# A change to a kernel

A Trainium2 kernel in raw Bass. Each change is traced through the code before it is run; then its result is given, and at the end why.

## The inputs

From the reference program:

~~~python
kernel_name = 'mk_perceiver_d1_seqx_r2_09b28c'
~~~

The reference program's inputs, by name, type and shape:

~~~text
x: float32 [8, 128, 512]
ctx_1024: float32 [8, 2048, 512]
L0_xattn_Wq: float32 [512, 512]
L0_xattn_Wk: float32 [512, 512]
L0_xattn_Wv: float32 [512, 512]
L0_xattn_Wo: float32 [512, 512]
L0_xattn_bo: float32 [512]
L0_attn_wq: float32 [512, 1024]
L0_attn_wk_down: float32 [512, 64]
L0_attn_wv_down: float32 [512, 64]
L0_attn_wk_up: float32 [32, 128]
L0_attn_wv_up: float32 [32, 128]
L0_attn_wo: float32 [1024, 512]
L0_ffn_Wg: float32 [512, 8]
L0_ffn_Wu: float32 [8, 512, 1024]
L0_ffn_Wd: float32 [8, 1024, 512]
L0_ffn_W1: float32 [512, 1024]
L0_ffn_W2: float32 [1024, 512]
~~~

## The kernel

This version passes the check below. Parts that the changes do not touch are left out, as marked.

~~~python
from contextlib import ExitStack
import concourse.bass as bass
from concourse import mybir
F32 = mybir.dt.float32
F32R = mybir.dt.float32r
U32 = mybir.dt.uint32
ALU = mybir.AluOpType
ACT = mybir.ActivationFunctionType
AX_X = mybir.AxisListType.X
P = 128
EPS = 1e-5
B, T, D = 8, 128, 512
M = 2048
XH, XD = 8, 64
SH, SKV, SD, LAT = 8, 2, 128, 32
REP = SH // SKV
E, F = 8, 1024
MAX_TILES = B * T // P + (2 * B * T - E) // P + E
DC = D // P
PAIRS = XH // 2
QT = 512
NQ = M // QT
MT = M // P
X_SCALE = XD ** -0.5
S_SCALE = SD ** -0.5
AHEAD = 1
def cross_attention(nc, x_ap, ctx_ap, wq_ap, wk_ap, wv_ap, q_dram, o_dram, rows_dram):
    with ExitStack() as ctx:
        def sb(name, shape, dt):
            return ctx.enter_context(nc.sbuf_tensor(name, shape, dt))
        def sem(name):
            return ctx.enter_context(nc.semaphore(name))
# ... lines 33 to 41 left out
        probs = sb("probs", [P, 2, M], F32)
        pT = sb("pT", [P, 2, MT, P], F32)
        on = sb("on", [P, PAIRS, P], F32)
        ident = sb("ident", [P, P], F32)
        one = sb("one", [P, 1], F32)
        zero = sb("zero", [P, D], F32)
        mhalf = sb("mhalf", [P, 1], F32)
        spread = sb("spread", [P, XH, XD], F32)
# ... lines 50 to 62 left out
        ps_s = ctx.enter_context(nc.psum_tensor("ps_s", [P, 4, 512], F32))
        ps_t = ctx.enter_context(nc.psum_tensor("ps_t", [P, 3, 4, P], F32))
        ps_o = ctx.enter_context(nc.psum_tensor("ps_o", [P, PAIRS, P], F32))
# ... lines 66 to 71 left out
        zeroed = sem("zeroed")
# ... lines 73 to 81 left out
        raw_in = [sem("raw_in0"), sem("raw_in1")]
        hi_done = sem("hi_done")
# ... lines 84 to 103 left out
        HB = B // 2
        HT = HB * T
        NW = 2 * DC // 2
        LB = NQ * DC // 2
        GQ = PAIRS + QT // P
        GB = NQ * GQ
        block = ctx.enter_context(nc.Block())
        @block.sync
        def _(sp):
            sp.dma_start(x_all[:, 0:HB], x_ap[0:HB].rearrange("b t d -> t b d")).then_inc(x_in[0], 16)
            sp.dma_start(wq, wq_ap.rearrange("(c p) n -> p c n", p=P)).then_inc(wq_in, 16)
            for n in range(NW):
                w_ap, c = (wk_ap, wv_ap)[n // 2], 2 * (n % 2)
                if n >= 2:
                    sp.wait_ge(split_done, n - 1)
                sp.dma_start(stage[:, n % 2], w_ap[c * P:(c + 2) * P, :].rearrange("(c p) n -> p c n", p=P)) \
                    .then_inc(raw_in[n % 2], 16)
            sp.wait_ge(zero_ok, 1)
            for n in range(B * T // P, MAX_TILES + 1):
                sp.dma_start(rows_dram[n], zero[:, :]).then_inc(zeroed, 16)
            with sp.Fori(0, B) as b:
                for k in range(LB):
                    sp.wait_ge(split_done, b * LB + (NW + k - 1))
                    sp.dma_start(stage[:, k % 2],
                                 ctx_ap[bass.ds(b, 1), k // 2, :, 2 * (k % 2):2 * (k % 2) + 2, :]
                                 .rearrange("o p c m -> (o p) c m")).then_inc(raw_in[k % 2], 16)
            sp.wait_ge(zeroed, 16 * (MAX_TILES + 1 - B * T // P))
        @block.gpsimd
        def _(pool):
            for count in (s_done, exp_done, pT_even, pT_odd, r_copied, on_done, o_stored):
                pool.sem_inc(count, AHEAD)
            pool.memset(zero[:, :], 0.0).then_inc(zero_ok, 1)
            pool.memset(one[:, :], 1.0).then_inc(ident_ok, 1)
            pool.memset(mhalf[:, :], -0.5).then_inc(ident_ok, 1)
            pool.memset(ident[:, :], 0.0).then_inc(ident_ok, 1)
            pool.wait_ge(ident_ok, 3)
            pool.affine_select(out=ident[:, :], in_=ident[:, :], compare_op=ALU.not_equal, fill=1.0, base=0,
                               pattern=[[-1, P]], channel_multiplier=1).then_inc(ident_ok, 1)
            pool.wait_ge(ident_ok, 4)
            def split(hi, lo, slot, loads, before):
                pool.wait_ge(raw_in[slot], loads)
                nc.gpsimd.tensor_tensor(hi, stage[:, slot], one[:, 0:1].unsqueeze(2).broadcast_to([P, 2, QT]),
                                        ALU.mult).then_inc(hi_done, 1)
                pool.wait_ge(hi_done, before + 1)
                nc.gpsimd.tensor_tensor(lo, stage[:, slot], hi, ALU.subtract).then_inc(split_done, 1)
            for half in range(2):
                pool.wait_ge(bn_done, (2 * HB + 1) * (half + 1))
                seqs = slice(half * HB, (half + 1) * HB)
                nc.gpsimd.tensor_tensor(rstd[:, seqs], rstd[:, seqs], mhalf[:, :].broadcast_to([P, HB]), ALU.pow) \
                    .then_inc(rstd_done, 1)
            for n in range(NW):
                w, c = (wk, wv)[n // 2], 2 * (n % 2)
                split(w[:, 0, c:c + 2, :], w[:, 1, c:c + 2, :], n % 2, 16 * (n // 2 + 1), n)
            with pool.Fori(0, B) as b:
                for k in range(LB):
                    g, c = k // 2, 2 * (k % 2)
                    if c == 0:
                        pool.wait_ge(proj_done, b * GB + GQ * (g + 1))
                    split(ctx_h[:, g % 2, c:c + 2, :], ctx_l[:, g % 2, c:c + 2, :], k % 2,
                          b * (16 * LB // 2) + 16 * (NW // 2 + k // 2 + 1), b * LB + (NW + k))
# ... lines 164 to 397 left out
def self_attention(nc, x_ap, bo_ap, wxo_ap, wq_ap, wkd_ap, wvd_ap, wku_ap, wvu_ap, wo_ap, wg_ap, up_ap, down_ap,
                   o_dram, rows_dram, x2, xn3, logits, wu, wd, w_loaded):
    with ExitStack() as ctx:
        def sb(name, shape, dt=F32):
            return ctx.enter_context(nc.sbuf_tensor(name, shape, dt))
        def sem(name):
            return ctx.enter_context(nc.semaphore(name))
# ... lines 405 to 412 left out
        ident = sb("ident2", [P, P])
# ... lines 414 to 432 left out
        banks = [ctx.enter_context(nc.psum_tensor(f"bank{i}", [P, 512], F32)) for i in range(8)]
        HOLDS = (("lat", "v"), ("qa", "kT"), ("qb",), ("sc0",), ("sc1",), ("pT0", "y0"), ("pT1", "y1"), ("wo",))
# ... lines 435 to 437 left out
        def place(name, s):
            for par in range(2):
                if name == f"out{par}":
                    return OUT[par], s
                if name == f"xT{par}":
                    return XT[par], s
                if name == f"x3T{par}":
                    return X3T[par], s + (B // 2 + B * len(HOLDS[X3T[par]]))
                if name == f"lg{par}":
                    return LG[par], s + B * len(HOLDS[LG[par]])
            i = next(i for i, names in enumerate(HOLDS) if name in names)
            before = B // 2 if i in OUT + XT else 0
            return i, s * len(HOLDS[i]) + (before + HOLDS[i].index(name))
        def bank(name):
            return banks[place(name, 0)[0]][:, :]
        def await_filled(eng, name, s):
            i, n = place(name, s)
            eng.wait_ge(filled[i], n + 1)
# ... lines 456 to 469 left out
        consts = sem("consts")
# ... lines 471 to 481 left out
        block = ctx.enter_context(nc.Block())
        @block.sync
        def _(sp):
            sp.dma_start(wxo[:, :, :], wxo_ap.rearrange("(c p) n -> p c n", p=P)).then_inc(wxo_in, 16)
            sp.dma_start(bo[:, :], bo_ap.rearrange("(a n) -> a n", a=1).broadcast_to([P, D])).then_inc(bo_in, 16)
            for i, ap in enumerate((wkd_ap, wvd_ap)):
                sp.dma_start(wdown[:, :, 2 * LAT * i:2 * LAT * (i + 1)], ap.rearrange("(c p) n -> p c n", p=P)) \
                    .then_inc(wkv_in, 16)
            sp.wait_ge(wup_zero, 1)
            for i in range(4):
                sp.dma_start(wup[LAT * i:LAT * (i + 1), i, :], (wku_ap, wvu_ap)[i // 2]).then_inc(wkv_in, 16)
            sp.dma_start(wq[:, :, :], wq_ap.rearrange("(c p) n -> p c n", p=P)).then_inc(wq_in, 16)
            for w, ap in ((wo, wo_ap), (wg, wg_ap)):
                sp.dma_start(w[:, :, :], ap.rearrange("(c p) n -> p c n", p=P)).then_inc(wo_in, 16)
            for s in range(2):
                sp.dma_start(wu[:, s], up_ap[s].rearrange("(c p) n -> p c n", p=P)).then_inc(w_loaded[s], 16)
                sp.dma_start(wd[:, s], down_ap[s].rearrange("(c p) n -> p c n", p=P)).then_inc(w_loaded[s], 16)
            sp.wait_ge(xn_done, 2 * B)
            sp.dma_start(rows_dram[0:B].rearrange("s t d -> t s d"), xn3[:, :, :]).then_inc(xn3_stored, 16)
            sp.wait_ge(xn3_stored, 16)
            for s in range(2):
                sp.wait_ge(w_loaded[s], 32)
        @block.gpsimd
        def _(pool):
            for count in copied:
                pool.sem_inc(count, AHEAD)
            pool.memset(mhalf[:, :], -0.5).then_inc(consts, 1)
            pool.memset(ident[:, :], 0.0).then_inc(consts, 1)
            pool.memset(mask[:, :], 0.0).then_inc(consts, 1)
            pool.wait_ge(bo_in, 16)
            pool.wait_ge(x_got, 16)
            for s in range(B):
                nc.gpsimd.tensor_tensor(x2[:, s, :], x2[:, s, :], bo[:, :], ALU.add).then_inc(xb_done, 1)
                if s == 0:
                    pool.wait_ge(consts, 3)
                    pool.memset(wup[:, :, :], 0.0).then_inc(wup_zero, 1)
                    pool.affine_select(out=ident[:, :], in_=ident[:, :], compare_op=ALU.not_equal, fill=1.0, base=0,
                                       pattern=[[-1, P]], channel_multiplier=1).then_inc(consts, 1)
                    pool.affine_select(out=mask[:, :], in_=mask[:, :], compare_op=ALU.is_ge, fill=-3.0e38, base=0,
                                       pattern=[[-1, P]], channel_multiplier=1).then_inc(consts, 1)
                pool.wait_ge(var_done, s + 1)
                nc.gpsimd.tensor_tensor(rstd[:, s % 2, :], rstd[:, s % 2, :], mhalf[:, :], ALU.pow) \
                    .then_inc(rstd_done, 1)
            with pool.Fori(0, B) as s:
                pool.wait_ge(var_done, s + (B + 1))
                nc.gpsimd.tensor_tensor(rstd[:, 0, :], rstd[:, 0, :], mhalf[:, :], ALU.pow).then_inc(rstd_done, 1)
        @block.tensor
        def _(pe):
            def accumulate(out, pieces):
                for c, (w, m) in enumerate(pieces):
                    mm = nc.tensor.matmul(out, w, m, start=(c == 0), stop=(c == len(pieces) - 1))
                return mm
# ... lines 534 to 659 left out
        def _(dve):
# ... lines 661 to 682 left out
            LN = 2
            FRONT, BACK = 2, 4
# ... lines 685 to 731 left out
            for s in range(B):
                name = f"lg{s % 2}"
                await_filled(dve, name, s // 2)
                nc.vector.tensor_copy(logits[:, s, :], bank(name)[:, 0:E]).then_inc(copied[place(name, 0)[0]], 1)
def experts(nc, up_ap, down_ap, out_ap, rows_dram, x2, xn3, logits, wu, wd, w_loaded):
    with ExitStack() as ctx:
        def sb(name, shape, dt=F32):
            return ctx.enter_context(nc.sbuf_tensor(name, shape, dt))
        def sem(name):
            return ctx.enter_context(nc.semaphore(name))
        FC = F // P
        NT = B * T // P
        ident = sb("ident3", [P, P])
        before = sb("before", [P, P])
        ones = sb("ones3", [P, P])
        row = sb("row", [P, D])
        rowT = sb("rowT", [P, DC, P])
        gT = sb("gT", [P, FC, P])
        y = sb("y", [P, D])
        picked = sb("picked", [P, 2, NT, D])
        hold = sb("hold3", [P, 1])
        iota = sb("iota", [P, E])
        thr = sb("thr", [P, NT - 1])
        probs = sb("probs3", [P, NT, E])
        lmax = sb("lmax", [P, NT])
        den = sb("den", [P, NT])
        rden = sb("rden3", [P, NT])
        top = sb("top", [P, NT, 8])
        index = sb("index", [P, NT, 8], U32)
        index_f = sb("index_f", [P, NT, 2])
        weight = sb("weight", [P, NT, 2])
        hit = sb("hit", [P, 2, NT, E])
        both = sb("both", [P, NT, E])
        rank = sb("rank", [P, NT, E])
        earlier = sb("earlier", [P, NT + 1, E])
        full = sb("full", [P, E, NT - 1])
        n_tiles = sb("n_tiles", [P, E])
        first = sb("first", [P, E + 1])
        first_i = sb("first_i", [P, E + 1], U32)
        slot = sb("slot", [P, 2, NT])
        slot_i = sb("slot_i", [P, 2, NT], U32)
        up_ps = ctx.enter_context(nc.psum_tensor("up_ps", [P, 2, 4, P], F32))
        down_ps = ctx.enter_context(nc.psum_tensor("down_ps", [P, D], F32))
        rowT_ps = ctx.enter_context(nc.psum_tensor("rowT_ps", [P, DC, P], F32))
        rank_ps = ctx.enter_context(nc.psum_tensor("rank_ps", [P, NT, E], F32, ))
        total_ps = ctx.enter_context(nc.psum_tensor("total_ps", [P, 512], F32))
        consts = sem("consts3")
        route = sem("route")
        e_done = sem("e_done")
        hits_done = sem("hits_done")
        counted = sem("counted")
        slots_done = sem("slots_done")
        firsts_done = sem("firsts_done")
        rows_sent = sem("rows_sent")
        row_in = sem("row_in")
        rowT_done = sem("rowT_done")
        rowT_copied = sem("rowT_copied")
        up_done = sem("up_done")
        gelu_done = sem("gelu_done")
        down_done = sem("down_done")
        y_copied = sem("y_copied")
        y_stored = sem("y_stored")
        got = [sem(f"got{t}") for t in range(NT)]
        mixed = sem("mixed")
        out_stored = sem("out_stored")
        block = ctx.enter_context(nc.Block())
        def bounds(eng, e):
            lo = eng.value_load(first_i[0:1, bass.ds(e, 1)], min_val=NT, max_val=MAX_TILES)
            hi = eng.value_load(first_i[0:1, bass.ds(e + 1, 1)], min_val=NT + 1, max_val=MAX_TILES)
            return lo, hi
        @block.sync
        def _(sp):
            def load_weights(s, par, done):
                sp.wait_ge(down_done, done)
                sp.dma_start(wu[:, par], up_ap[bass.ds(s, 1)].rearrange("o (c p) n -> p (o c) n", p=P)) \
                    .then_inc(w_loaded[par], 16)
                sp.dma_start(wd[:, par], down_ap[bass.ds(s, 1)].rearrange("o (c p) n -> p (o c) n", p=P)) \
                    .then_inc(w_loaded[par], 16)
            def store_tiles(e):
                with sp.Fori(*bounds(sp, e)) as t:
                    sp.wait_ge(y_copied, t + (AHEAD + 1))
                    sp.dma_start(rows_dram[bass.ds(t, 1)].rearrange("o p d -> (o p) d"), y[:, :]).then_inc(y_stored, 16)
            sp.wait_ge(firsts_done, 1)
            with sp.Fori(0, E // 2 - 1) as j:
                for k in range(2):
                    done = sp.value_load(first_i[0:1, bass.ds(j * 2 + k, 1)], min_val=NT, max_val=MAX_TILES)
                    load_weights(j * 2 + (k + 2), k, done)
                    store_tiles(j * 2 + k)
            done = sp.value_load(first_i[0:1, E - 2:E - 1], min_val=NT, max_val=MAX_TILES)
            load_weights(E, 0, done)
            for e in (E - 2, E - 1):
                store_tiles(e)
            for t in range(NT):
                sp.wait_ge(mixed, 2 * (t + 1))
                sp.dma_start(out_ap[t], x2[:, t, :]).then_inc(out_stored, 16)
            sp.wait_ge(out_stored, 16 * NT)
        @block.gpsimd
        def _(pool):
# ... lines 830 to 843 left out
            pool.wait_ge(slots_done, 1)
# ... lines 845 to 850 left out
            pool.wait_ge(firsts_done, 1)
            pool.wait_ge(rows_sent, 16 * 2 * NT)
            end = pool.value_load(first_i[0:1, E:E + 1], min_val=NT, max_val=MAX_TILES)
            pool.wait_ge(y_stored, end * 16)
            nc.gpsimd.tensor_tensor(hold[:, :], hold[:, :], hold[:, :], ALU.add)
            for t in range(NT):
                for k in range(2):
                    pool.indirect_dma_start(
                        out=picked[:, k, t, :], out_offset=None,
# ... lines 860 to 862 left out
        def _(pe):
            def turn(n):
                pe.wait_ge(row_in, n * 16 + 16)
                pe.wait_ge(rowT_copied, n + AHEAD)
                for c in range(DC):
                    mm = nc.tensor.transpose(rowT_ps[:, c, :], row[:, c * P:(c + 1) * P], ident[:, :])
                mm.then_inc(rowT_done, 1)
            def tile(t, par):
                pe.wait_ge(rowT_copied, t + (AHEAD + 1))
                for n in range(2):
                    pe.wait_ge(gelu_done, t * 2 + (n + 1 - 2 + 2 * AHEAD))
                    for i in range(4):
                        f = 4 * n + i
                        for c in range(DC):
                            mm = nc.tensor.matmul(up_ps[:, n, i, :], wu[:, par, c, f * P:(f + 1) * P], rowT[:, c, :],
                                                  start=(c == 0), stop=(c == DC - 1))
                    mm.then_inc(up_done, 1)
                turn(t + 1)
                pe.wait_ge(y_copied, t + AHEAD)
                for f in range(FC):
                    if f % 4 == 0:
                        pe.wait_ge(gelu_done, t * 2 + (f // 4 + 1 + AHEAD))
                    mm = nc.tensor.matmul(down_ps[:, :], gT[:, f, :], wd[:, par, f, :],
                                          start=(f == 0), stop=(f == FC - 1))
                mm.then_inc(down_done, 1)
            pe.wait_ge(consts, 8)
            turn(0)
            tile(0, 0)
            pe.wait_ge(hits_done, 1)
            nc.tensor.matmul(rank_ps[:, :, :], before[:, :], both[:, :, :], start=True, stop=True)
            nc.tensor.matmul(total_ps[:, 0:NT * E], ones[:, :], both[:, :, :], start=True, stop=True) \
                .then_inc(counted, 1)
            with pe.Fori(1, NT) as t:
                tile(t, 0)
            pe.wait_ge(firsts_done, 1)
            with pe.Fori(0, E // 2) as j:
                for k in range(2):
                    with pe.Fori(*bounds(pe, j * 2 + k)) as t:
                        pe.wait_ge(w_loaded[1 - k], j * 32 + (32 + 32 * k))
                        tile(t, 1 - k)
        @block.scalar
        def _(act):
            def load_row(n):
                act.dma_start(row[:, :], rows_dram[bass.ds(n, 1)].rearrange("o p d -> (o p) d")).then_inc(row_in, 16)
            def tile(t, before_load=None):
                act.wait_ge(rowT_done, t + 1)
                if before_load:
                    before_load()
                load_row(t + 1)
                for n in range(2):
                    act.wait_ge(up_done, t * 2 + (n + 1))
                    nc.scalar.activation(gT[:, 4 * n:4 * n + 4, :], up_ps[:, n], ACT.Gelu).then_inc(gelu_done, 1)
            act.sem_inc(gelu_done, AHEAD)
            act.dma_start(row[:, :], rows_dram[0]).then_inc(row_in, 16)
            act.wait_ge(route, 2)
            nc.scalar.activation(probs[:, :, :], probs[:, :, :], ACT.Exp).then_inc(e_done, 1)
            with act.Fori(0, NT - 1) as t:
                tile(t)
            tile(NT - 1, lambda: act.wait_ge(rows_sent, 16 * 2 * NT))
            act.wait_ge(firsts_done, 1)
            with act.Fori(0, E) as e:
                with act.Fori(*bounds(act, e)) as t:
                    tile(t)
            act.wait_ge(row_in, 16)
        @block.vector
        def _(dve):
            steps = [0]
            def link(ins):
                steps[0] += 1
                ins.then_inc(route, 1)
                dve.wait_ge(route, steps[0])
            def copy_rowT(n):
                dve.wait_ge(rowT_done, n + 1)
                nc.vector.tensor_copy(rowT[:, :, :], rowT_ps[:, :, :]).then_inc(rowT_copied, 1)
            def add_shared(t):
                dve.wait_ge(down_done, t + 1)
                x2t = x2[:, bass.ds(t, 1), :].rearrange("p o d -> p (o d)")
                nc.vector.tensor_tensor(x2t, down_ps[:, :], x2t, ALU.add).then_inc(y_copied, 1)
            def spread(ap):
                return ap.unsqueeze(2).broadcast_to([P, NT, E])
            dve.sem_inc(rowT_copied, AHEAD)
            dve.sem_inc(y_copied, AHEAD)
            copy_rowT(0)
            link(nc.vector.tensor_reduce(lmax[:, :], logits[:, :, :], AX_X, ALU.max))
            link(nc.vector.tensor_tensor(probs[:, :, :], logits[:, :, :], spread(lmax[:, :]), ALU.subtract))
            dve.wait_ge(e_done, 1)
            link(nc.vector.tensor_reduce(den[:, :], probs[:, :, :], AX_X, ALU.add))
            link(nc.vector.reciprocal(rden[:, :], den[:, :]))
            link(nc.vector.tensor_tensor(probs[:, :, :], probs[:, :, :], spread(rden[:, :]), ALU.mult))
            for t in range(NT):
                last = nc.vector.max(top[:, t, :], probs[:, t, :])
            link(last)
            for t in range(NT):
                last = nc.vector.max_index(index[:, t, :], top[:, t, :], probs[:, t, :])
            link(last)
            link(nc.vector.tensor_copy(index_f[:, :, :], index[:, :, 0:2]))
            dve.wait_ge(consts, 8)
            for k in range(2):
                link(nc.vector.tensor_tensor(hit[:, k], iota[:, :].unsqueeze(1).broadcast_to([P, NT, E]),
                                             index_f[:, :, k:k + 1].broadcast_to([P, NT, E]), ALU.is_equal))
            nc.vector.tensor_tensor(both[:, :, :], hit[:, 0], hit[:, 1], ALU.add).then_inc(hits_done, 1)
            link(nc.vector.tensor_tensor(den[:, :], top[:, :, 0], top[:, :, 1], ALU.add))
            link(nc.vector.reciprocal(rden[:, :], den[:, :]))
            link(nc.vector.tensor_tensor(weight[:, :, :], top[:, :, 0:2], rden[:, :].unsqueeze(2)
                                         .broadcast_to([P, NT, 2]), ALU.mult))
            link(nc.vector.memset(earlier[:, 0, :], 0.0))
            link(nc.vector.memset(first[:, 0:1], float(NT)))
            copy_rowT(1)
            add_shared(0)
            dve.wait_ge(counted, 1)
            for t in range(NT):
                link(nc.vector.tensor_tensor(earlier[:, t + 1, :], total_ps[:, t * E:(t + 1) * E], earlier[:, t, :],
                                             ALU.add))
            link(nc.vector.tensor_tensor(full[:, :, :], earlier[:, NT, :].unsqueeze(2).broadcast_to([P, E, NT - 1]),
                                         thr[:, :].unsqueeze(1).broadcast_to([P, E, NT - 1]), ALU.is_gt))
            link(nc.vector.tensor_reduce(n_tiles[:, :], full[:, :, :], AX_X, ALU.add))
            for e in range(E):
                link(nc.vector.tensor_scalar(first[:, e + 1:e + 2], n_tiles[:, e:e + 1], first[:, e:e + 1], 1.0,
                                             ALU.add, ALU.add))
            nc.vector.tensor_copy(first_i[:, :], first[:, :]).then_inc(firsts_done, 1)
            link(nc.vector.tensor_tensor(rank[:, :, :], rank_ps[:, :, :], earlier[:, 0:NT, :], ALU.add))
            link(nc.vector.scalar_tensor_tensor(out=rank[:, :, :], in0=first[:, 0:E].unsqueeze(1)
                                                .broadcast_to([P, NT, E]), scalar=float(P), in1=rank[:, :, :],
                                                op0=ALU.mult, op1=ALU.add))
            for k in range(2):
                link(nc.vector.tensor_tensor(hit[:, k], hit[:, k], rank[:, :, :], ALU.mult))
                link(nc.vector.tensor_reduce(slot[:, k, :], hit[:, k], AX_X, ALU.add))
            nc.vector.tensor_copy(slot_i[:, :, :], slot[:, :, :]).then_inc(slots_done, 1)
            with dve.Fori(1, NT) as t:
                copy_rowT(t + 1)
                add_shared(t)
            dve.wait_ge(firsts_done, 1)
            with dve.Fori(0, E) as e:
                with dve.Fori(*bounds(dve, e)) as t:
                    copy_rowT(t + 1)
                    dve.wait_ge(down_done, t + 1)
                    dve.wait_ge(y_stored, t * 16)
                    nc.vector.tensor_copy(y[:, :], down_ps[:, :]).then_inc(y_copied, 1)
            for t in range(NT):
                dve.wait_ge(got[t], 32)
                for k in range(2):
                    nc.vector.scalar_tensor_tensor(out=x2[:, t, :], in0=picked[:, k, t, :], scalar=weight[:, t, k:k + 1],
                                                   in1=x2[:, t, :], op0=ALU.mult, op1=ALU.add).then_inc(mixed, 1)
                    if k == 0:
                        dve.wait_ge(mixed, 2 * t + 1)
def perceiver_block(nc, x, ctx_t, xq, xk, xv, xo, xbo, sq, skd, svd, sku, svu, so, gate, up, down, out):
    q_dram = nc.dram_tensor("q_scratch", (2, PAIRS, P, B * T), F32, kind="Internal").ap()
    o_dram = nc.dram_tensor("o_scratch", (B, P, PAIRS, T), F32, kind="Internal").ap()
    rows_dram = nc.dram_tensor("rows_scratch", (MAX_TILES + 1, P, D), F32, kind="Internal").ap()
    cross_attention(nc, x, ctx_t, xq, xk, xv, q_dram, o_dram, rows_dram)
    with ExitStack() as ctx:
        x2 = ctx.enter_context(nc.sbuf_tensor("x2", [P, B, D], F32))
        xn3 = ctx.enter_context(nc.sbuf_tensor("xn3", [P, B, D], F32))
        logits = ctx.enter_context(nc.sbuf_tensor("logits", [P, B, E], F32))
        wu = ctx.enter_context(nc.sbuf_tensor("wu", [P, 2, DC, F], F32))
        wd = ctx.enter_context(nc.sbuf_tensor("wd", [P, 2, F // P, D], F32))
        w_loaded = [ctx.enter_context(nc.semaphore(f"w_loaded{i}")) for i in range(2)]
        self_attention(nc, x, xbo, xo, sq, skd, svd, sku, svu, so, gate, up, down, o_dram, rows_dram,
                       x2, xn3, logits, wu, wd, w_loaded)
        experts(nc, up, down, out, rows_dram, x2, xn3, logits, wu, wd, w_loaded)
def kernel(**inputs):
# ... lines 1024 to 1040 left out
    for name, v in laid:
        v = _np.ascontiguousarray(v)
        arrays[f"in_{name}_dram"] = v
        args.append(nc.dram_tensor(f"in_{name}_dram", v.shape, _mybir.dt.from_np(v.dtype), kind="ExternalInput").ap())
    args.append(nc.dram_tensor("out_0_dram", (B, T, D), _mybir.dt.float32, kind="ExternalOutput").ap())
# ... lines 1046 to 1049 left out
~~~

## The check

Each version is built for the chip and then run in the instruction-level simulator with its race detector on. The run must end, and the outputs must be finite and agree with the reference within bounds. A version can fail by a data race, a semaphore race, a deadlock, NaN or inf, wrong values, a read of memory that it has not written, or a refusal by the build. The simulator fills memory that was never written with NaN and refuses most reads of bytes that still belong to an earlier tile. The race detector takes semaphore waits and drains, with what follows from them, as order. Queue order serves between TensorE's matmuls and transposes, except in the row-tile case below; on another engine it does not order a compute instruction's write after an earlier compute instruction's read, whatever the distance. It also counts as data races, when nothing orders them, two engines on one PSUM bank and 32-partition quadrant, reads included; two matmuls from different row tiles of one tiling mode into one bank and quadrant; and two Pool instructions in which different Q7 cores both read or both write the same 16 partitions, the cores being counted from each operand's start partition. A wait on an engine's compute instruction covers its earlier compute instructions. Most reads of SBUF or PSUM bytes last written under another tensor's name are refused, padding included.

## Change 1, to the kernel above

~~~diff
--- before.py
+++ after.py
@@ -24,6 +24,19 @@
 X_SCALE = XD ** -0.5
 S_SCALE = SD ** -0.5
 AHEAD = 1
+CH = 8
+def weight_chunk(up, down, i):
+    if i < DC:
+        return up[:, i, :]
+    return down[:, 2 * (i - DC):2 * (i - DC) + 2, :].rearrange("p f n -> p (f n)")
+def weight_source(up_ap, down_ap, i):
+    if i < DC:
+        return up_ap[i * P:(i + 1) * P, :]
+    return down_ap[2 * (i - DC) * P:2 * (i - DC + 1) * P, :].rearrange("(f p) n -> p f n", p=P)
+def raw_chunk(raw_u, raw_d, i):
+    if i < DC:
+        return raw_u[:, i, :]
+    return raw_d[:, 2 * (i - DC):2 * (i - DC) + 2, :]
 def cross_attention(nc, x_ap, ctx_ap, wq_ap, wk_ap, wv_ap, q_dram, o_dram, rows_dram):
     with ExitStack() as ctx:
         def sb(name, shape, dt):
@@ -119,7 +132,7 @@
                 sp.dma_start(stage[:, n % 2], w_ap[c * P:(c + 2) * P, :].rearrange("(c p) n -> p c n", p=P)) \
                     .then_inc(raw_in[n % 2], 16)
             sp.wait_ge(zero_ok, 1)
-            for n in range(B * T // P, MAX_TILES + 1):
+            for n in range(B * T // P, MAX_TILES + 2):
                 sp.dma_start(rows_dram[n], zero[:, :]).then_inc(zeroed, 16)
             with sp.Fori(0, B) as b:
                 for k in range(LB):
@@ -127,7 +140,7 @@
                     sp.dma_start(stage[:, k % 2],
                                  ctx_ap[bass.ds(b, 1), k // 2, :, 2 * (k % 2):2 * (k % 2) + 2, :]
                                  .rearrange("o p c m -> (o p) c m")).then_inc(raw_in[k % 2], 16)
-            sp.wait_ge(zeroed, 16 * (MAX_TILES + 1 - B * T // P))
+            sp.wait_ge(zeroed, 16 * (MAX_TILES + 2 - B * T // P))
         @block.gpsimd
         def _(pool):
             for count in (s_done, exp_done, pT_even, pT_odd, r_copied, on_done, o_stored):
@@ -396,7 +409,7 @@
                 dve.wait_ge(r_copied, b + (AHEAD + 1))
                 nc.vector.tensor_tensor(on[:, :, :], ps_o[:, :, :], on[:, :, :], ALU.mult).then_inc(on_done, 1)
 def self_attention(nc, x_ap, bo_ap, wxo_ap, wq_ap, wkd_ap, wvd_ap, wku_ap, wvu_ap, wo_ap, wg_ap, up_ap, down_ap,
-                   o_dram, rows_dram, x2, xn3, logits, wu, wd, w_loaded):
+                   o_dram, rows_dram, x2, xn3, logits, raw_u, raw_d, hu, hd, raw_in, hi_done, one):
     with ExitStack() as ctx:
         def sb(name, shape, dt=F32):
             return ctx.enter_context(nc.sbuf_tensor(name, shape, dt))
@@ -479,6 +492,7 @@
         exp_done = sem("exp_done2")
         p_done = sem("p_done")
         xn3_stored = sem("xn3_stored")
+        one_set = sem("one_set")
         block = ctx.enter_context(nc.Block())
         @block.sync
         def _(sp):
@@ -493,14 +507,14 @@
             sp.dma_start(wq[:, :, :], wq_ap.rearrange("(c p) n -> p c n", p=P)).then_inc(wq_in, 16)
             for w, ap in ((wo, wo_ap), (wg, wg_ap)):
                 sp.dma_start(w[:, :, :], ap.rearrange("(c p) n -> p c n", p=P)).then_inc(wo_in, 16)
-            for s in range(2):
-                sp.dma_start(wu[:, s], up_ap[s].rearrange("(c p) n -> p c n", p=P)).then_inc(w_loaded[s], 16)
-                sp.dma_start(wd[:, s], down_ap[s].rearrange("(c p) n -> p c n", p=P)).then_inc(w_loaded[s], 16)
+            for i in range(CH):
+                sp.dma_start(raw_chunk(raw_u, raw_d, i), weight_source(up_ap[0], down_ap[0], i)) \
+                    .then_inc(raw_in[i], 16)
             sp.wait_ge(xn_done, 2 * B)
             sp.dma_start(rows_dram[0:B].rearrange("s t d -> t s d"), xn3[:, :, :]).then_inc(xn3_stored, 16)
             sp.wait_ge(xn3_stored, 16)
-            for s in range(2):
-                sp.wait_ge(w_loaded[s], 32)
+            for i in range(CH):
+                sp.wait_ge(raw_in[i], 16)
         @block.gpsimd
         def _(pool):
             for count in copied:
@@ -508,6 +522,7 @@
             pool.memset(mhalf[:, :], -0.5).then_inc(consts, 1)
             pool.memset(ident[:, :], 0.0).then_inc(consts, 1)
             pool.memset(mask[:, :], 0.0).then_inc(consts, 1)
+            pool.memset(one[:, :], 1.0).then_inc(one_set, 1)
             pool.wait_ge(bo_in, 16)
             pool.wait_ge(x_got, 16)
             for s in range(B):
@@ -522,9 +537,14 @@
                 pool.wait_ge(var_done, s + 1)
                 nc.gpsimd.tensor_tensor(rstd[:, s % 2, :], rstd[:, s % 2, :], mhalf[:, :], ALU.pow) \
                     .then_inc(rstd_done, 1)
-            with pool.Fori(0, B) as s:
+            pool.wait_ge(one_set, 1)
+            for s in range(B):
                 pool.wait_ge(var_done, s + (B + 1))
                 nc.gpsimd.tensor_tensor(rstd[:, 0, :], rstd[:, 0, :], mhalf[:, :], ALU.pow).then_inc(rstd_done, 1)
+                if s < CH:
+                    pool.wait_ge(raw_in[s], 16)
+                    nc.gpsimd.tensor_tensor(weight_chunk(hu, hd, s), weight_chunk(raw_u, raw_d, s),
+                                            one[:, 0:1].broadcast_to([P, F]), ALU.mult).then_inc(hi_done, 1)
         @block.tensor
         def _(pe):
             def accumulate(out, pieces):
@@ -733,7 +753,7 @@
                 name = f"lg{s % 2}"
                 await_filled(dve, name, s // 2)
                 nc.vector.tensor_copy(logits[:, s, :], bank(name)[:, 0:E]).then_inc(copied[place(name, 0)[0]], 1)
-def experts(nc, up_ap, down_ap, out_ap, rows_dram, x2, xn3, logits, wu, wd, w_loaded):
+def experts(nc, up_ap, down_ap, out_ap, rows_dram, x2, xn3, logits, raw_u, raw_d, hu0, hd0, raw_in, hi_done, one):
     with ExitStack() as ctx:
         def sb(name, shape, dt=F32):
             return ctx.enter_context(nc.sbuf_tensor(name, shape, dt))
@@ -741,14 +761,23 @@
             return ctx.enter_context(nc.semaphore(name))
         FC = F // P
         NT = B * T // P
+        NH = F // 512
+        hu = [hu0, sb("hu1", [P, DC, F], F32R)]
+        hd = [hd0, sb("hd1", [P, FC, D], F32R)]
+        lu = sb("lu", [P, DC, F], F32R)
+        ld = sb("ld", [P, FC, D], F32R)
         ident = sb("ident3", [P, P])
         before = sb("before", [P, P])
         ones = sb("ones3", [P, P])
         row = sb("row", [P, D])
-        rowT = sb("rowT", [P, DC, P])
-        gT = sb("gT", [P, FC, P])
+        rowT_h = sb("rowT_h", [P, DC, P], F32R)
+        rowT_l = sb("rowT_l", [P, DC, P], F32R)
+        g = sb("g", [P, NH, 512])
+        gT_h = sb("gT_h", [P, FC, P], F32R)
+        gT_l = sb("gT_l", [P, FC, P], F32R)
         y = sb("y", [P, D])
-        picked = sb("picked", [P, 2, NT, D])
+        second = sb("second", [P, NT, D])
+        picked = [xn3, second]
         hold = sb("hold3", [P, 1])
         iota = sb("iota", [P, E])
         thr = sb("thr", [P, NT - 1])
@@ -770,7 +799,8 @@
         first_i = sb("first_i", [P, E + 1], U32)
         slot = sb("slot", [P, 2, NT])
         slot_i = sb("slot_i", [P, 2, NT], U32)
-        up_ps = ctx.enter_context(nc.psum_tensor("up_ps", [P, 2, 4, P], F32))
+        up_ps = ctx.enter_context(nc.psum_tensor("up_ps", [P, NH, 512], F32))
+        gT_ps = ctx.enter_context(nc.psum_tensor("gT_ps", [P, NH, 4, P], F32))
         down_ps = ctx.enter_context(nc.psum_tensor("down_ps", [P, D], F32))
         rowT_ps = ctx.enter_context(nc.psum_tensor("rowT_ps", [P, DC, P], F32))
         rank_ps = ctx.enter_context(nc.psum_tensor("rank_ps", [P, NT, E], F32, ))
@@ -785,10 +815,15 @@
         rows_sent = sem("rows_sent")
         row_in = sem("row_in")
         rowT_done = sem("rowT_done")
-        rowT_copied = sem("rowT_copied")
+        rowTh_done = sem("rowTh_done")
+        rowTl_done = sem("rowTl_done")
         up_done = sem("up_done")
         gelu_done = sem("gelu_done")
+        gT_done = sem("gT_done")
+        gTh_done = sem("gTh_done")
+        gTl_done = sem("gTl_done")
         down_done = sem("down_done")
+        lo_done = sem("lo_done")
         y_copied = sem("y_copied")
         y_stored = sem("y_stored")
         got = [sem(f"got{t}") for t in range(NT)]
@@ -801,25 +836,20 @@
             return lo, hi
         @block.sync
         def _(sp):
-            def load_weights(s, par, done):
-                sp.wait_ge(down_done, done)
-                sp.dma_start(wu[:, par], up_ap[bass.ds(s, 1)].rearrange("o (c p) n -> p (o c) n", p=P)) \
-                    .then_inc(w_loaded[par], 16)
-                sp.dma_start(wd[:, par], down_ap[bass.ds(s, 1)].rearrange("o (c p) n -> p (o c) n", p=P)) \
-                    .then_inc(w_loaded[par], 16)
+            def load_raw(s):
+                for i in range(CH):
+                    sp.wait_ge(lo_done, CH * (s - 1) + i + 1)
+                    sp.dma_start(raw_chunk(raw_u, raw_d, i), weight_source(up_ap[s], down_ap[s], i)) \
+                        .then_inc(raw_in[i], 16)
             def store_tiles(e):
                 with sp.Fori(*bounds(sp, e)) as t:
                     sp.wait_ge(y_copied, t + (AHEAD + 1))
                     sp.dma_start(rows_dram[bass.ds(t, 1)].rearrange("o p d -> (o p) d"), y[:, :]).then_inc(y_stored, 16)
+            load_raw(1)
             sp.wait_ge(firsts_done, 1)
-            with sp.Fori(0, E // 2 - 1) as j:
-                for k in range(2):
-                    done = sp.value_load(first_i[0:1, bass.ds(j * 2 + k, 1)], min_val=NT, max_val=MAX_TILES)
-                    load_weights(j * 2 + (k + 2), k, done)
-                    store_tiles(j * 2 + k)
-            done = sp.value_load(first_i[0:1, E - 2:E - 1], min_val=NT, max_val=MAX_TILES)
-            load_weights(E, 0, done)
-            for e in (E - 2, E - 1):
+            for e in range(E):
+                if e + 2 <= E:
+                    load_raw(e + 2)
                 store_tiles(e)
             for t in range(NT):
                 sp.wait_ge(mixed, 2 * (t + 1))
@@ -841,6 +871,11 @@
                                pattern=[[-1, P]], channel_multiplier=1).then_inc(consts, 1)
             pool.affine_select(out=before[:, :], in_=before[:, :], compare_op=ALU.is_ge, fill=1.0, base=0,
                                pattern=[[-1, P]], channel_multiplier=1).then_inc(consts, 1)
+            def round_weights(s):
+                for i in range(CH):
+                    pool.wait_ge(raw_in[i], 16 * (s + 1))
+                    nc.gpsimd.tensor_tensor(weight_chunk(hu[s % 2], hd[s % 2], i), weight_chunk(raw_u, raw_d, i),
+                                            one[:, 0:1].broadcast_to([P, F]), ALU.mult).then_inc(hi_done, 1)
             pool.wait_ge(slots_done, 1)
             for t in range(NT):
                 for k in range(2):
@@ -848,82 +883,126 @@
                         out=rows_dram.rearrange("n p d -> (n p) d"),
                         out_offset=bass.IndirectOffsetOnAxis(ap=slot_i[:, k, t:t + 1], axis=0),
                         in_=xn3[:, t, :], in_offset=None).then_inc(rows_sent, 16)
+            round_weights(1)
             pool.wait_ge(firsts_done, 1)
+            for s in range(2, E + 1):
+                if s == 2:
+                    pool.wait_ge(down_done, NT)
+                else:
+                    pool.wait_ge(down_done, pool.value_load(first_i[0:1, s - 2:s - 1], min_val=NT, max_val=MAX_TILES))
+                round_weights(s)
             pool.wait_ge(rows_sent, 16 * 2 * NT)
             end = pool.value_load(first_i[0:1, E:E + 1], min_val=NT, max_val=MAX_TILES)
+            pool.wait_ge(row_in, end * 16 + 32)
             pool.wait_ge(y_stored, end * 16)
             nc.gpsimd.tensor_tensor(hold[:, :], hold[:, :], hold[:, :], ALU.add)
             for t in range(NT):
                 for k in range(2):
                     pool.indirect_dma_start(
-                        out=picked[:, k, t, :], out_offset=None,
+                        out=picked[k][:, t, :], out_offset=None,
                         in_=rows_dram.rearrange("n p d -> (n p) d"),
                         in_offset=bass.IndirectOffsetOnAxis(ap=slot_i[:, k, t:t + 1], axis=0)).then_inc(got[t], 16)
         @block.tensor
         def _(pe):
             def turn(n):
                 pe.wait_ge(row_in, n * 16 + 16)
-                pe.wait_ge(rowT_copied, n + AHEAD)
+                pe.wait_ge(rowTh_done, n + AHEAD)
+                pe.wait_ge(rowTl_done, n + AHEAD)
                 for c in range(DC):
                     mm = nc.tensor.transpose(rowT_ps[:, c, :], row[:, c * P:(c + 1) * P], ident[:, :])
                 mm.then_inc(rowT_done, 1)
-            def tile(t, par):
-                pe.wait_ge(rowT_copied, t + (AHEAD + 1))
-                for n in range(2):
-                    pe.wait_ge(gelu_done, t * 2 + (n + 1 - 2 + 2 * AHEAD))
-                    for i in range(4):
-                        f = 4 * n + i
-                        for c in range(DC):
-                            mm = nc.tensor.matmul(up_ps[:, n, i, :], wu[:, par, c, f * P:(f + 1) * P], rowT[:, c, :],
-                                                  start=(c == 0), stop=(c == DC - 1))
+            def turn_hidden(t, n):
+                pe.wait_ge(gelu_done, t * 2 + (n + 1))
+                pe.wait_ge(gTl_done, t * 2 + (n + 2 * AHEAD - 1))
+                for i in range(4):
+                    mm = nc.tensor.transpose(gT_ps[:, n, i, :], g[:, n, i * P:(i + 1) * P], ident[:, :])
+                mm.then_inc(gT_done, 1)
+            def tile(t, par, chunks):
+                wu, wd = hu[par], hd[par]
+                pe.wait_ge(hi_done, chunks + DC)
+                for n in range(NH):
+                    cols = slice(n * 512, (n + 1) * 512)
+                    if n == 0:
+                        pe.wait_ge(rowTh_done, t + (AHEAD + 1))
+                    for c in range(DC):
+                        nc.tensor.matmul(up_ps[:, n, :], rowT_h[:, c, :], wu[:, c, cols], start=(c == 0), stop=False)
+                    if n == 0:
+                        pe.wait_ge(rowTl_done, t + (AHEAD + 1))
+                    for c in range(DC):
+                        nc.tensor.matmul(up_ps[:, n, :], rowT_l[:, c, :], wu[:, c, cols], start=False, stop=False)
+                for n in range(NH):
+                    cols = slice(n * 512, (n + 1) * 512)
+                    for c in range(DC):
+                        if n == 0:
+                            pe.wait_ge(lo_done, chunks + (c + 1))
+                        mm = nc.tensor.matmul(up_ps[:, n, :], rowT_h[:, c, :], lu[:, c, cols], start=False,
+                                              stop=(c == DC - 1))
                     mm.then_inc(up_done, 1)
+                turn_hidden(t, 0)
                 turn(t + 1)
+                turn_hidden(t, 1)
+                pe.wait_ge(hi_done, chunks + CH)
                 pe.wait_ge(y_copied, t + AHEAD)
                 for f in range(FC):
                     if f % 4 == 0:
-                        pe.wait_ge(gelu_done, t * 2 + (f // 4 + 1 + AHEAD))
-                    mm = nc.tensor.matmul(down_ps[:, :], gT[:, f, :], wd[:, par, f, :],
-                                          start=(f == 0), stop=(f == FC - 1))
+                        pe.wait_ge(gTh_done, t * 2 + (f // 4 + 1))
+                    nc.tensor.matmul(down_ps[:, :], gT_h[:, f, :], wd[:, f, :], start=(f == 0), stop=False)
+                for f in range(FC):
+                    if f % 4 == 0:
+                        pe.wait_ge(gTl_done, t * 2 + (f // 4 + 2 * AHEAD + 1))
+                    nc.tensor.matmul(down_ps[:, :], gT_l[:, f, :], wd[:, f, :], start=False, stop=False)
+                for f in range(FC):
+                    if f % 2 == 0:
+                        pe.wait_ge(lo_done, chunks + (DC + f // 2 + 1))
+                    mm = nc.tensor.matmul(down_ps[:, :], gT_h[:, f, :], ld[:, f, :], start=False, stop=(f == FC - 1))
                 mm.then_inc(down_done, 1)
             pe.wait_ge(consts, 8)
             turn(0)
-            tile(0, 0)
+            tile(0, 0, 0)
+            tile(1, 0, 0)
             pe.wait_ge(hits_done, 1)
             nc.tensor.matmul(rank_ps[:, :, :], before[:, :], both[:, :, :], start=True, stop=True)
             nc.tensor.matmul(total_ps[:, 0:NT * E], ones[:, :], both[:, :, :], start=True, stop=True) \
                 .then_inc(counted, 1)
-            with pe.Fori(1, NT) as t:
-                tile(t, 0)
+            with pe.Fori(2, NT) as t:
+                tile(t, 0, 0)
             pe.wait_ge(firsts_done, 1)
             with pe.Fori(0, E // 2) as j:
                 for k in range(2):
                     with pe.Fori(*bounds(pe, j * 2 + k)) as t:
-                        pe.wait_ge(w_loaded[1 - k], j * 32 + (32 + 32 * k))
-                        tile(t, 1 - k)
+                        tile(t, 1 - k, j * (2 * CH) + CH * (k + 1))
         @block.scalar
         def _(act):
             def load_row(n):
                 act.dma_start(row[:, :], rows_dram[bass.ds(n, 1)].rearrange("o p d -> (o p) d")).then_inc(row_in, 16)
+            def round_row(n):
+                act.wait_ge(rowT_done, n + 1)
+                nc.scalar.activation(rowT_h[:, :, :], rowT_ps[:, :, :], ACT.Copy).then_inc(rowTh_done, 1)
             def tile(t, before_load=None):
-                act.wait_ge(rowT_done, t + 1)
+                for n in range(NH):
+                    act.wait_ge(up_done, t * 2 + (n + 1))
+                    nc.scalar.activation(g[:, n, :], up_ps[:, n, :], ACT.Gelu).then_inc(gelu_done, 1)
+                for n in range(NH):
+                    act.wait_ge(gT_done, t * 2 + (n + 1))
+                    nc.scalar.activation(gT_h[:, 4 * n:4 * n + 4, :], gT_ps[:, n], ACT.Copy).then_inc(gTh_done, 1)
+                round_row(t + 1)
                 if before_load:
                     before_load()
-                load_row(t + 1)
-                for n in range(2):
-                    act.wait_ge(up_done, t * 2 + (n + 1))
-                    nc.scalar.activation(gT[:, 4 * n:4 * n + 4, :], up_ps[:, n], ACT.Gelu).then_inc(gelu_done, 1)
-            act.sem_inc(gelu_done, AHEAD)
+                load_row(t + 2)
+            act.sem_inc(rowTh_done, AHEAD)
             act.dma_start(row[:, :], rows_dram[0]).then_inc(row_in, 16)
+            round_row(0)
+            load_row(1)
             act.wait_ge(route, 2)
             nc.scalar.activation(probs[:, :, :], probs[:, :, :], ACT.Exp).then_inc(e_done, 1)
-            with act.Fori(0, NT - 1) as t:
+            with act.Fori(0, NT - 2) as t:
                 tile(t)
-            tile(NT - 1, lambda: act.wait_ge(rows_sent, 16 * 2 * NT))
+            tile(NT - 2, lambda: act.wait_ge(rows_sent, 16 * 2 * NT))
+            tile(NT - 1)
             act.wait_ge(firsts_done, 1)
             with act.Fori(0, E) as e:
                 with act.Fori(*bounds(act, e)) as t:
                     tile(t)
-            act.wait_ge(row_in, 16)
         @block.vector
         def _(dve):
             steps = [0]
@@ -931,20 +1010,36 @@
                 steps[0] += 1
                 ins.then_inc(route, 1)
                 dve.wait_ge(route, steps[0])
-            def copy_rowT(n):
-                dve.wait_ge(rowT_done, n + 1)
-                nc.vector.tensor_copy(rowT[:, :, :], rowT_ps[:, :, :]).then_inc(rowT_copied, 1)
+            def row_rest(n):
+                dve.wait_ge(rowTh_done, n + (AHEAD + 1))
+                nc.vector.tensor_tensor(rowT_l[:, :, :], rowT_ps[:, :, :], rowT_h[:, :, :], ALU.subtract) \
+                    .then_inc(rowTl_done, 1)
+            def hidden_rest(t):
+                for n in range(NH):
+                    dve.wait_ge(gTh_done, t * 2 + (n + 1))
+                    nc.vector.tensor_tensor(gT_l[:, 4 * n:4 * n + 4, :], gT_ps[:, n], gT_h[:, 4 * n:4 * n + 4, :],
+                                            ALU.subtract).then_inc(gTl_done, 1)
+            def weights_rest(s):
+                for i in range(CH):
+                    dve.wait_ge(hi_done, s * CH + (i + 1))
+                    nc.vector.tensor_tensor(weight_chunk(lu, ld, i), weight_chunk(raw_u, raw_d, i),
+                                            weight_chunk(hu[s % 2], hd[s % 2], i), ALU.subtract).then_inc(lo_done, 1)
             def add_shared(t):
                 dve.wait_ge(down_done, t + 1)
                 x2t = x2[:, bass.ds(t, 1), :].rearrange("p o d -> p (o d)")
                 nc.vector.tensor_tensor(x2t, down_ps[:, :], x2t, ALU.add).then_inc(y_copied, 1)
             def spread(ap):
                 return ap.unsqueeze(2).broadcast_to([P, NT, E])
-            dve.sem_inc(rowT_copied, AHEAD)
+            dve.sem_inc(rowTl_done, AHEAD)
+            dve.sem_inc(gTl_done, 2 * AHEAD)
             dve.sem_inc(y_copied, AHEAD)
-            copy_rowT(0)
+            row_rest(0)
             link(nc.vector.tensor_reduce(lmax[:, :], logits[:, :, :], AX_X, ALU.max))
             link(nc.vector.tensor_tensor(probs[:, :, :], logits[:, :, :], spread(lmax[:, :]), ALU.subtract))
+            weights_rest(0)
+            hidden_rest(0)
+            row_rest(1)
+            add_shared(0)
             dve.wait_ge(e_done, 1)
             link(nc.vector.tensor_reduce(den[:, :], probs[:, :, :], AX_X, ALU.add))
             link(nc.vector.reciprocal(rden[:, :], den[:, :]))
@@ -967,8 +1062,9 @@
                                          .broadcast_to([P, NT, 2]), ALU.mult))
             link(nc.vector.memset(earlier[:, 0, :], 0.0))
             link(nc.vector.memset(first[:, 0:1], float(NT)))
-            copy_rowT(1)
-            add_shared(0)
+            hidden_rest(1)
+            row_rest(2)
+            add_shared(1)
             dve.wait_ge(counted, 1)
             for t in range(NT):
                 link(nc.vector.tensor_tensor(earlier[:, t + 1, :], total_ps[:, t * E:(t + 1) * E], earlier[:, t, :],
@@ -988,38 +1084,45 @@
                 link(nc.vector.tensor_tensor(hit[:, k], hit[:, k], rank[:, :, :], ALU.mult))
                 link(nc.vector.tensor_reduce(slot[:, k, :], hit[:, k], AX_X, ALU.add))
             nc.vector.tensor_copy(slot_i[:, :, :], slot[:, :, :]).then_inc(slots_done, 1)
-            with dve.Fori(1, NT) as t:
-                copy_rowT(t + 1)
+            with dve.Fori(2, NT) as t:
+                hidden_rest(t)
+                row_rest(t + 1)
                 add_shared(t)
             dve.wait_ge(firsts_done, 1)
-            with dve.Fori(0, E) as e:
+            for e in range(E):
+                weights_rest(e + 1)
                 with dve.Fori(*bounds(dve, e)) as t:
-                    copy_rowT(t + 1)
+                    hidden_rest(t)
+                    row_rest(t + 1)
                     dve.wait_ge(down_done, t + 1)
                     dve.wait_ge(y_stored, t * 16)
                     nc.vector.tensor_copy(y[:, :], down_ps[:, :]).then_inc(y_copied, 1)
             for t in range(NT):
                 dve.wait_ge(got[t], 32)
                 for k in range(2):
-                    nc.vector.scalar_tensor_tensor(out=x2[:, t, :], in0=picked[:, k, t, :], scalar=weight[:, t, k:k + 1],
+                    nc.vector.scalar_tensor_tensor(out=x2[:, t, :], in0=picked[k][:, t, :], scalar=weight[:, t, k:k + 1],
                                                    in1=x2[:, t, :], op0=ALU.mult, op1=ALU.add).then_inc(mixed, 1)
                     if k == 0:
                         dve.wait_ge(mixed, 2 * t + 1)
 def perceiver_block(nc, x, ctx_t, xq, xk, xv, xo, xbo, sq, skd, svd, sku, svu, so, gate, up, down, out):
     q_dram = nc.dram_tensor("q_scratch", (2, PAIRS, P, B * T), F32, kind="Internal").ap()
     o_dram = nc.dram_tensor("o_scratch", (B, P, PAIRS, T), F32, kind="Internal").ap()
-    rows_dram = nc.dram_tensor("rows_scratch", (MAX_TILES + 1, P, D), F32, kind="Internal").ap()
+    rows_dram = nc.dram_tensor("rows_scratch", (MAX_TILES + 2, P, D), F32, kind="Internal").ap()
     cross_attention(nc, x, ctx_t, xq, xk, xv, q_dram, o_dram, rows_dram)
     with ExitStack() as ctx:
         x2 = ctx.enter_context(nc.sbuf_tensor("x2", [P, B, D], F32))
         xn3 = ctx.enter_context(nc.sbuf_tensor("xn3", [P, B, D], F32))
         logits = ctx.enter_context(nc.sbuf_tensor("logits", [P, B, E], F32))
-        wu = ctx.enter_context(nc.sbuf_tensor("wu", [P, 2, DC, F], F32))
-        wd = ctx.enter_context(nc.sbuf_tensor("wd", [P, 2, F // P, D], F32))
-        w_loaded = [ctx.enter_context(nc.semaphore(f"w_loaded{i}")) for i in range(2)]
+        raw_u = ctx.enter_context(nc.sbuf_tensor("raw_u", [P, DC, F], F32))
+        raw_d = ctx.enter_context(nc.sbuf_tensor("raw_d", [P, F // P, D], F32))
+        hu = ctx.enter_context(nc.sbuf_tensor("hu0", [P, DC, F], F32R))
+        hd = ctx.enter_context(nc.sbuf_tensor("hd0", [P, F // P, D], F32R))
+        one = ctx.enter_context(nc.sbuf_tensor("one2", [P, 1], F32))
+        raw_in = [ctx.enter_context(nc.semaphore(f"raw_in_w{i}")) for i in range(CH)]
+        hi_done = ctx.enter_context(nc.semaphore("hi_done_w"))
         self_attention(nc, x, xbo, xo, sq, skd, svd, sku, svu, so, gate, up, down, o_dram, rows_dram,
-                       x2, xn3, logits, wu, wd, w_loaded)
-        experts(nc, up, down, out, rows_dram, x2, xn3, logits, wu, wd, w_loaded)
+                       x2, xn3, logits, raw_u, raw_d, hu, hd, raw_in, hi_done, one)
+        experts(nc, up, down, out, rows_dram, x2, xn3, logits, raw_u, raw_d, hu, hd, raw_in, hi_done, one)
 def kernel(**inputs):
     import numpy as _np
     import concourse.bacc as _bacc
~~~

### Trace

1. Hunks in order.
- Helpers: chunks 0–3 are `up[:, i, :]`; chunks 4–7 are pairs of `down` rows.
- `cross_attention`: zeroes `rows_dram[8..32]`, waits for `zeroed` 400.
- `self_attention`: SP loads set 0 into `raw_u`/`raw_d` (`raw_in[i]`); Pool sets `one` and rounds into `hu0`/`hd0` (`hi_done`).
- `experts` buffers: `hu1`, `hd1`, `lu`, `ld`, `rowT_h/l`, `g`, `gT_h/l`, `second`; `picked = [xn3, second]`; PSUM `gT_ps`.
- SP: `load_raw`, unrolled expert loop.
- Pool: `round_weights`, a wait on `row_in`.
- PE: three-term matmuls, `turn_hidden`, two peeled tiles.
- ACT: `round_row`, loads two rows ahead, last wait removed.
- DVE: `row_rest`, `hidden_rest`, `weights_rest`.
- `perceiver_block`: 33 rows, new tensors and semaphores.

2. Space in `experts`, per partition. `x2`, `xn3`, `raw_u`, `raw_d`, `hu0`, `hd0`, `hu1`, `hd1`, `lu`, `ld`, `second` are 16 KiB each: 176 KiB. `row` 2, `rowT_h/l` 4, `g` 4, `gT_h/l` 8, `y` 2, three [P, P] constants 1.5: 197.5 KiB. The routing tensors add about 3.1 KiB: 200.5 KiB. The Trainium skill, "SBUF — State Buffer", gives about 208 KiB usable, leaving 7 KiB. In `self_attention` the four weight tensors take the 64 KiB that `wu` and `wd` took. PSUM: 2+2+1+1+1+1 = 8 banks, all that exist.

3. Operands. Pool touches SBUF only, all operands from partition 0. DVE's subtracts have at most one PSUM input (`rowT_ps`, `gT_ps[:, n]`). The DMAs are F32 to F32, so SP does not cast. Every matmul pairs two F32R operands and writes 512 fp32 columns, one bank. The two `up_ps` groups are open together but in separate banks, each with one `start=True`; the Trainium skill, "PSUM — Partial Sum Buffer", limits the clearing to the output's bank. The chunks are [P, 1024] on all three sides, and `(f p) n -> p f n` matches the old layout.

4. Weight ring. Set s uses `hu[s % 2]`; expert 2j+k uses set 2j+k+1, so `par = 1 - k` and `chunks = 8(2j+k+1)`: 8 for expert 0, 64 for expert 7.
- Is raw chunk i overwritten early? `sp.wait_ge(lo_done, CH * (s - 1) + i + 1)` names DVE's subtract of set s−1, which waited for Pool's `hi_done`. Both readers are done, and each `raw_in[i]` has one DMA in flight.
- Is `hu[s % 2]` overwritten under PE? s=2 waits `down_done` 8. s=3 waits `first[1]`, the end of expert 0 (set 1). s=8 waits `first[6]`, the end of expert 5 (set 6). DVE's read of that set precedes `lo_done`, which PE waited on.
- `lu`/`ld` are single. `weights_rest(1)` follows `add_shared(7)` with `down_done` 8. `weights_rest(e + 1)` follows the last tile's `dve.wait_ge(down_done, t + 1)`; every expert has a tile, as `first` adds `n_tiles + 1`.
- PE reads after `hi_done` chunks+4 and chunks+8, and `lo_done` chunks+1..8, one per chunk. Each read has its writer.

5. Row path, with both counts preloaded to 1. `turn(0)` waits 1 and 1. `round_row(0)` raises `rowTh_done` to 2, `row_rest(0)` waits 2 and raises `rowTl_done` to 2, `tile(0)` waits 2 on each. `turn(t + 1)` waits t+2 on both, so ACT and DVE have left `rowT_ps`, and DVE reads it only after ACT. `round_row(t + 1)` waits `rowT_done` t+2, raised by a transpose queued behind the up matmuls, so their reads of `rowT_h/l` are covered. `load_row(t + 2)` is issued after that same wait, when `row` has been read.

6. Hidden path. `gelu_done` lost its preload; `turn_hidden` waits 2t+n+1: 1, 2 at t=0 and 15, 16 at t=7, exactly the Gelu of that half. The same waits free `up_ps` for tile t+1. `gTl_done` starts at 2; half n of tile t−1 raises it to 2t+n+1, the value `turn_hidden` waits for before writing `gT_ps[:, n]`. At t=0 the waits 1 and 2 are met by the single `sem_inc` of 2 and guard nothing. The down matmuls wait 2t+f//4+3, the current tile's halves. `g` is rewritten after `up_done` of t+1, behind the transposes. `gT_h` is rewritten after `gT_done` of t+1, which follows PE's down matmuls and DVE's read. ACT on bank n=1 may overlap DVE on bank n=0; the banks differ.

7. Is there a cycle at the start? ACT: row 0, `round_row(0)`, `load_row(1)`, `route` 2, Exp, tile 0. DVE gives `route` 2 before `weights_rest(0)`, whose `hi_done` 8 came from the earlier block (CH = B = 8). `e_done` precedes ACT's tile 0. `hits_done` comes after `add_shared(0)`, PE reaches it after tile 1, and DVE runs `hidden_rest(1)`, `row_rest(2)`, `add_shared(1)` before `counted`. All are met.

8. Is there a cycle in the expert loop? `load_raw(1)` needs `lo_done` 1..8 only. `load_raw(2)` needs `weights_rest(1)`, which needs `round_weights(1)`, after `slots_done`. `load_raw(3)` stands after `store_tiles(0)` and needs `weights_rest(2)`, which precedes expert 1's tiles. So no store that DVE's `y_stored` wait needs sits behind a load waiting on it. The last load is set 8 at e=6. The first 128 counts of `y_stored` are not raised in the printed lines; lines 830–843 are left out and unchanged.

9. `rows_dram`. Tile 6 loads row 8 after `rows_sent` 256; tile 7 loads row 9 later on the same queue. MAX_TILES = 8+15+8 = 31, the last tile end−1 loads row end+1 ≤ 32, which exists and is zeroed; 25 DMAs give 400. The store to row t follows `y_copied`, hence PE's wait on that row's load. Rows 0..end+1 are end+2 loads, so `pool.wait_ge(row_in, end * 16 + 32)` replaces ACT's removed wait with the full count.

10. `xn3` as gather target. Its readers are the scatters; `pool.wait_ge(rows_sent, 16 * 2 * NT)` precedes the gathers. The earlier store was awaited through `xn3_stored`. DVE reads after `got[t]` 32.

11. Values. hi·hi + lo·hi + hi·lo omits only lo·lo, a second-order term. `up_ps` now holds tokens on partitions, and the transposes restore the `gT` layout.

12. Weighing. No race, cycle or unwritten read appeared. What remains is possible only: register use from the unrolled `bounds` loads and the `chunks` waits, on which the Trainium skill does not say a limit; PSUM at exactly 8 banks; the wait for 1 on a count that steps to 2. The riskiest new access is DVE's rewrite of single-buffered `lu`/`ld`, closed by `dve.wait_ge(down_done, t + 1)`. The version is expected to pass.

Verdict before the run: it passes the check (chance of passing: 69 in 100).

### Result

The version passed the check. It also gave the right result on a Trainium2 chip.

## Why change 1 passed

A near version deadlocked:

~~~text
DeadlockException: Deadlock detected!
simulate(): machine quiescent with 14 timeline(s) still parked — deadlock:
  The program has branches, so an instruction said to be still to come may never run.
  Core 0: SP is stuck at I-2824 (DMACopy, kernel.py:842): lo_done (Sem202) is 0 and must be >= 1. Nothing found on this core adds to it.
  Core 0: PL is stuck at I-3251 (RegisterMove, just before kernel.py:882): slots_done (Sem189) is 0 and must be >= 1. Nothing found on this core adds to it.
  Core 0: PE is stuck at I-3556 (Matmult, kernel.py:911): rowTl_done (Sem195) is 0 and must be >= 1. Nothing found on this core adds to it.
[cut]
~~~

From that version to this one (the hunks that bear on the fault; 2 others are left out):

~~~diff
--- before.py
+++ after.py
@@ -1023,7 +1023,6 @@
                 for i in range(CH):
                     dve.wait_ge(hi_done, s * CH + (i + 1))
-                    for k in range(2):
-                        @block_parity(k, s)
-                        def _(): pass
+                    nc.vector.tensor_tensor(weight_chunk(lu, ld, i), weight_chunk(raw_u, raw_d, i),
+                                            weight_chunk(hu[s % 2], hd[s % 2], i), ALU.subtract).then_inc(lo_done, 1)
             def add_shared(t):
                 dve.wait_ge(down_done, t + 1)
@@ -1032,4 +1031,78 @@
             def spread(ap):
                 return ap.unsqueeze(2).broadcast_to([P, NT, E])
+            dve.sem_inc(rowTl_done, AHEAD)
+            dve.sem_inc(gTl_done, 2 * AHEAD)
+            dve.sem_inc(y_copied, AHEAD)
+            row_rest(0)
+            link(nc.vector.tensor_reduce(lmax[:, :], logits[:, :, :], AX_X, ALU.max))
+            link(nc.vector.tensor_tensor(probs[:, :, :], logits[:, :, :], spread(lmax[:, :]), ALU.subtract))
+            weights_rest(0)
+            hidden_rest(0)
+            row_rest(1)
+            add_shared(0)
+            dve.wait_ge(e_done, 1)
+            link(nc.vector.tensor_reduce(den[:, :], probs[:, :, :], AX_X, ALU.add))
+            link(nc.vector.reciprocal(rden[:, :], den[:, :]))
+            link(nc.vector.tensor_tensor(probs[:, :, :], probs[:, :, :], spread(rden[:, :]), ALU.mult))
+            for t in range(NT):
+                last = nc.vector.max(top[:, t, :], probs[:, t, :])
+            link(last)
+            for t in range(NT):
+                last = nc.vector.max_index(index[:, t, :], top[:, t, :], probs[:, t, :])
+            link(last)
+            link(nc.vector.tensor_copy(index_f[:, :, :], index[:, :, 0:2]))
+            dve.wait_ge(consts, 8)
+            for k in range(2):
+                link(nc.vector.tensor_tensor(hit[:, k], iota[:, :].unsqueeze(1).broadcast_to([P, NT, E]),
+                                             index_f[:, :, k:k + 1].broadcast_to([P, NT, E]), ALU.is_equal))
+            nc.vector.tensor_tensor(both[:, :, :], hit[:, 0], hit[:, 1], ALU.add).then_inc(hits_done, 1)
+            link(nc.vector.tensor_tensor(den[:, :], top[:, :, 0], top[:, :, 1], ALU.add))
+            link(nc.vector.reciprocal(rden[:, :], den[:, :]))
+            link(nc.vector.tensor_tensor(weight[:, :, :], top[:, :, 0:2], rden[:, :].unsqueeze(2)
+                                         .broadcast_to([P, NT, 2]), ALU.mult))
+            link(nc.vector.memset(earlier[:, 0, :], 0.0))
+            link(nc.vector.memset(first[:, 0:1], float(NT)))
+            hidden_rest(1)
+            row_rest(2)
+            add_shared(1)
+            dve.wait_ge(counted, 1)
+            for t in range(NT):
+                link(nc.vector.tensor_tensor(earlier[:, t + 1, :], total_ps[:, t * E:(t + 1) * E], earlier[:, t, :],
+                                             ALU.add))
+            link(nc.vector.tensor_tensor(full[:, :, :], earlier[:, NT, :].unsqueeze(2).broadcast_to([P, E, NT - 1]),
+                                         thr[:, :].unsqueeze(1).broadcast_to([P, E, NT - 1]), ALU.is_gt))
+            link(nc.vector.tensor_reduce(n_tiles[:, :], full[:, :, :], AX_X, ALU.add))
+            for e in range(E):
+                link(nc.vector.tensor_scalar(first[:, e + 1:e + 2], n_tiles[:, e:e + 1], first[:, e:e + 1], 1.0,
+                                             ALU.add, ALU.add))
+            nc.vector.tensor_copy(first_i[:, :], first[:, :]).then_inc(firsts_done, 1)
+            link(nc.vector.tensor_tensor(rank[:, :, :], rank_ps[:, :, :], earlier[:, 0:NT, :], ALU.add))
+            link(nc.vector.scalar_tensor_tensor(out=rank[:, :, :], in0=first[:, 0:E].unsqueeze(1)
+                                                .broadcast_to([P, NT, E]), scalar=float(P), in1=rank[:, :, :],
+                                                op0=ALU.mult, op1=ALU.add))
+            for k in range(2):
+                link(nc.vector.tensor_tensor(hit[:, k], hit[:, k], rank[:, :, :], ALU.mult))
+                link(nc.vector.tensor_reduce(slot[:, k, :], hit[:, k], AX_X, ALU.add))
+            nc.vector.tensor_copy(slot_i[:, :, :], slot[:, :, :]).then_inc(slots_done, 1)
+            with dve.Fori(2, NT) as t:
+                hidden_rest(t)
+                row_rest(t + 1)
+                add_shared(t)
+            dve.wait_ge(firsts_done, 1)
+            for e in range(E):
+                weights_rest(e + 1)
+                with dve.Fori(*bounds(dve, e)) as t:
+                    hidden_rest(t)
+                    row_rest(t + 1)
+                    dve.wait_ge(down_done, t + 1)
+                    dve.wait_ge(y_stored, t * 16)
+                    nc.vector.tensor_copy(y[:, :], down_ps[:, :]).then_inc(y_copied, 1)
+            for t in range(NT):
+                dve.wait_ge(got[t], 32)
+                for k in range(2):
+                    nc.vector.scalar_tensor_tensor(out=x2[:, t, :], in0=picked[k][:, t, :], scalar=weight[:, t, k:k + 1],
+                                                   in1=x2[:, t, :], op0=ALU.mult, op1=ALU.add).then_inc(mixed, 1)
+                    if k == 0:
+                        dve.wait_ge(mixed, 2 * t + 1)
 def perceiver_block(nc, x, ctx_t, xq, xk, xv, xo, xbo, sq, skd, svd, sku, svu, so, gate, up, down, out):
     q_dram = nc.dram_tensor("q_scratch", (2, PAIRS, P, B * T), F32, kind="Internal").ap()
~~~

The change makes PE's first transpose in `experts` depend on a new count, `rowTl_done`, that only the vector block raises. `turn(0)` now holds `pe.wait_ge(rowTl_done, n + AHEAD)`, a wait for 1 before any `row_rest` has run. Only `dve.sem_inc(rowTl_done, AHEAD)` can meet it, because `row_rest(0)` needs `rowTh_done` 2, which needs `rowT_done` 1 from that same transpose. The rule comes from the code and the message: every wait needs an increment that can be reached without passing that wait.

The near version defined the DVE helpers but issued none of the body, and its `weights_rest` had no `.then_inc(lo_done, 1)`. The message matches: PE stuck on `rowTl_done` 0, needing 1; SP on `lo_done` 0, needing 1, the first wait of `load_raw(1)`; Pool on `slots_done` 0. The restored lines raise each one: the preload, `weights_rest(0)`, and `nc.vector.tensor_copy(slot_i[:, :, :], slot[:, :, :]).then_inc(slots_done, 1)`. On a chip such unmet waits would hang (not run).

The tightest data hazard is the single `lu`/`ld` pair: `weights_rest(e + 1)` rewrites it only after `dve.wait_ge(down_done, t + 1)` for the last tile using the previous set. Removing that wait was not run. The product omits lo·lo, a second-order rounding term.

The trace in hindsight. The forecast was right. Steps 4 to 9 decided it: they matched the new waits in `experts` to reachable increments, including the preloads in step 5 and `weights_rest(0)` in step 7, the lines whose absence hung the near version. One sentence of step 3 is too wide: "every matmul" holds for the matmuls in `tile`, while the unchanged matmuls into `rank_ps` and `total_ps` take F32 operands and write 64 columns. Step 8 left the first 128 counts of `y_stored` to left-out lines, and step 10's account of the scatters as `xn3`'s readers rested on diff context. The result settles the doubts of step 12: the build accepted the unrolled `bounds` loads and all 8 PSUM banks, and the wait for 1 on `gTl_done`, preloaded by 2, raised no semaphore race.

To carry over. When a raw Bass change adds semaphores between engines, find for each new wait of the first trip the increment or `sem_inc` preload that meets it, and confirm that the line is actually issued in an engine's body, not only defined in a helper.
